# A change to a kernel

A Trainium2 kernel in raw Bass. Each change is traced through the code before it is run; then its result is given, and at the end why.

## The inputs

From the reference program:

~~~python
kernel_name = 'mk_adj_ffn_d1_adj_r2_a2bb0b'
_drawn_inputs = setup_inputs
def setup_inputs(seed: int=0):
    np.random.seed(seed)
    _w = jnp.asarray
    def _rec_inputs():
        import jax
        import jax.numpy as jnp
        _gk = jax.random.key(seed)
        x = -0.0002928 + 1 * jax.random.normal(jax.random.fold_in(_gk, 1), (2048, 256), jnp.float32)
        _w = (1.0 + jnp.arange(2048, dtype=jnp.float32)) ** (-0.5)
        _w = _w / _w.mean()
        _pij = jnp.clip(0.00195312 * _w[:, None] * _w[None, :], 0.0, 1.0)
        _a = jax.random.uniform(jax.random.fold_in(_gk, 2), (2048, 2048)) < _pij
        _a = jnp.logical_or(_a, jnp.eye(2048, dtype=bool))
        _af = _a.astype(jnp.float32)
        _af = _af * jax.random.uniform(jax.random.fold_in(_gk, 3), (2048, 2048), jnp.float32, 0.05, 1)
        adj = _af
        return (x, adj)
    x, adj = _rec_inputs()
    def _L0_gnn_setup():
        import jax, jax.numpy as jnp
        import numpy as np
        N = 4096
        DIN = 256
        DOUT = 256
        key = jax.random.key(seed)
        k1, k2, k3 = jax.random.split(key, 3)
        x = jax.random.normal(k1, (N, DIN), dtype=jnp.float32)
        adj = jax.random.uniform(k2, (N, N), dtype=jnp.float32)
        W = jax.random.normal(k3, (DIN, DOUT), dtype=jnp.float32) * (1.0 / np.sqrt(DIN))
        b = jnp.zeros((DOUT,), dtype=jnp.float32)
        return {'x': x, 'adj': adj, 'W': W, 'b': b}
    _L0_gnn_all = _L0_gnn_setup()
    _L0_gnn_in = {k: v for k, v in _L0_gnn_all.items() if k in ('W', 'b')}
    del _L0_gnn_all
    def _L0_ffn_setup():
        import jax, jax.numpy as jnp
        import numpy as np
        TOP_K = 2
        key = jax.random.key(seed)
        ks = jax.random.split(key, 4)
        B, S, D, H, E = (2, 2048, 256, 1024, 8)
        scale_in = 1.0 / np.sqrt(D)
        scale_h = 1.0 / np.sqrt(H)
        return {'x': jax.random.normal(ks[0], (B, S, D), dtype=jnp.float32), 'gate_w': jax.random.normal(ks[1], (D, E), dtype=jnp.float32) * scale_in, 'gate_b': jnp.zeros((E,), dtype=jnp.float32), 'w1': jax.random.normal(ks[2], (E, D, H), dtype=jnp.float32) * scale_in, 'b1': jnp.zeros((E, H), dtype=jnp.float32), 'w2': jax.random.normal(ks[3], (E, H, D), dtype=jnp.float32) * scale_h, 'b2': jnp.zeros((E, D), dtype=jnp.float32)}
    _L0_ffn_all = _L0_ffn_setup()
    _L0_ffn_in = {k: v for k, v in _L0_ffn_all.items() if k in ('gate_w', 'gate_b', 'w1', 'b1', 'w2', 'b2')}
    del _L0_ffn_all
    return {'x': x, 'adj': adj, 'L0_gnn_W': _L0_gnn_in['W'], 'L0_gnn_b': _L0_gnn_in['b'], 'L0_ffn_gate_w': _L0_ffn_in['gate_w'], 'L0_ffn_gate_b': _L0_ffn_in['gate_b'], 'L0_ffn_w1': _L0_ffn_in['w1'], 'L0_ffn_b1': _L0_ffn_in['b1'], 'L0_ffn_w2': _L0_ffn_in['w2'], 'L0_ffn_b2': _L0_ffn_in['b2']}
def setup_inputs(seed=0):
    import zlib
    import numpy as np
    out = dict(_drawn_inputs(seed))
    spreads = {'L0_gnn_b': (0.0, 0.1),
     'L0_ffn_gate_b': (0.0, 0.1),
     'L0_ffn_b1': (0.0, 0.296),
     'L0_ffn_b2': (0.0, 0.1)}
    factors = {}
    for name, (base, spread) in spreads.items():
        noise = np.random.default_rng([zlib.crc32(name.encode()), seed]).standard_normal(out[name].shape)
        drawn = base * np.exp(spread * noise) if base else spread * noise
        out[name] = jnp.asarray(drawn.astype(out[name].dtype))
    for name, factor in factors.items():
        out[name] = (out[name] * factor).astype(out[name].dtype)
    return out
~~~

## The kernel

This version passes the check below. Parts that the changes do not touch are left out, as marked.

~~~python
from contextlib import ExitStack
import concourse.bass as bass
from concourse import mybir
F32, F16, BF16 = mybir.dt.float32, mybir.dt.float16, mybir.dt.bfloat16
I32, U32 = mybir.dt.int32, mybir.dt.uint32
ACT, ALU, AX = mybir.ActivationFunctionType, mybir.AluOpType, mybir.AxisListType
P = 128
N, D, H, E, TOPK = 2048, 256, 1024, 8, 2
T = N // P
KD = D // P
HT = H // P
NT = TOPK * T + E - 1
REGION = N + P
EMPTY = E * REGION
ROW = D + E + 1
GATE0, IDCOL = D, D + E
EPS = 1e-5
XSCALE = 2.0 ** 11
EXPO_UNIT = 1 << 23
U = 4
EARLY = 4
ORDER = [0, 4, 1, 5, 2, 6, 3, 7, 8, 9, 10, 11, 12, 13, 14, 15]
BANKS = [0, 4, 0, 4, 1, 4, 1, 4, 0, 1, 4, 0, 1, 4, 0, 1]
HALF = [0, 0, 1, 0, 0, 0, 1, 0, 0, 0, 0, 0, 0, 0, 0, 0]
PREP = [0, 2, 1, 3, 4, 5, 6, 7]
RB = 3
LOOPS = NT // U
WCOLS = KD * H
def build(nc, t):
    ctx = ExitStack()
    with ctx:
        def sb(name, shape, dt=F32):
            return ctx.enter_context(nc.sbuf_tensor(name, shape, dt))
        def sem(name):
            return ctx.enter_context(nc.semaphore(name))
        arena = sb("arena", [P, T * N])
        x_all = sb("x_all", [P, T, D])
        Y = sb("Y", [P, T, D])
        stage = sb("stage", [P, 2, WCOLS])
        b2r = sb("b2r", [P, E, D])
        gnnb = sb("gnnb", [P, D])
        W = sb("W", [P, KD, D])
        gw = sb("gw", [P, KD, E])
        gb = sb("gb", [P, E])
        b1 = sb("b1", [P, E, HT])
        xn = sb("xn", [P, 2, D])
        xnT = sb("xnT", [P, 2, D])
        x1 = sb("x1", [P, 2, D])
        row = sb("row", [P, RB, ROW])
        red = sb("red", [P, 2, P])
        scratch = sb("scratch", [P, WCOLS // 2])
# ... lines 52 to 56 left out
        before = sb("before", [P, P], BF16)
        iota8 = sb("iota8", [P, E])
        eoff = sb("eoff", [P, E])
        tokid = sb("tokid", [P, T])
        iotat = sb("iotat", [P, NT])
        stats = sb("stats", [P, T, 6])
        mv = sb("mv", [P, T, 2])
        veps = sb("veps", [P, T])
        rstd = sb("rstd", [P, T])
# ... lines 66 to 89 left out
        ss = sb("ss", [P, E, 3])
# ... lines 91 to 94 left out
        sc = sb("sc", [P, E, 3], I32)
# ... lines 96 to 104 left out
        PS = ctx.enter_context(nc.psum_tensor("PS", [P, 8, 512], F32))
        halfwords = arena[:, :].bitcast(F16).rearrange("p (e w n) -> p e w n", e=E, w=2)
        w1v = halfwords[:, :, 0, :]
        w2v = halfwords[:, :, 1, :]
        def region(s):
            return PS[:, BANKS[s], HALF[s] * D:(HALF[s] + 1) * D]
        def turned(b):
            return PS[:, 2 + b, 0:D]
        def psum_Y(b):
            return PS[:, 4 + b, 0:D]
        def psum_sum(i):
            return PS[:, 6 + i % 2, 0:1]
        psum_norm, psum_rank = PS[:, 5, 0:3], PS[:, 7, 0:E]
        psum_logits, psum_count = PS[:, 6, 0:E], PS[:, 6, E:2 * E]
        def psum_h(h):
            return PS[:, h // 2, (h % 2) * P:(h % 2 + 1) * P]
        junk = scratch[:, :].bitcast(BF16)
        cmp = scratch[0:1, 0:2 * E * NT].rearrange("p (q e t) -> p q e t", q=2, e=E)
        xflat = x_all[:, :, :].rearrange("p t d -> p (t d)")
        yflat = Y[:, :, :].rearrange("p t d -> p (t d)")
        g = xflat[:, 0:2 * H].rearrange("p (b n) -> p b n", b=2)
        hs = xflat[:, 2 * H:4 * H].bitcast(F16).rearrange("p (b q n) -> p b q n", b=2, q=2)
# ... lines 127 to 131 left out
        lin = W[:, 0, :]
        tt = lin[0:1, 0:6 * NT].rearrange("p (q t) -> p q t", q=6)
        xs = nc.dram_tensor("xs", (EMPTY + P, ROW), F32).ap()
        out = t["out"]
        x_in, small_in, late_in = [sem("x_in0"), sem("x_in1")], sem("small_in"), sem("late_in")
        adj_in = [sem(f"adj_in{i}") for i in range(T)]
        w_in = [sem("w1_in"), sem("w2_in")]
        const_chain, consts = sem("const_chain"), sem("consts")
        dve_chain = sem("dve_chain")
        veps_ready, rstd_ready = sem("veps_ready"), sem("rstd_ready")
        xn_ready, xnT_psum, xnT_ready = sem("xn_ready"), sem("xnT_psum"), sem("xnT_ready")
        Y_psum, Y_ready = sem("Y_psum"), sem("Y_ready")
        red_ready, rowsum_ready = sem("red_ready"), sem("rowsum_ready")
        deg_ready, deg_pow, dinv_ready = sem("deg_ready"), sem("deg_pow"), sem("dinv_ready")
        agg_ready, lin_done, x1_ready, x1_stored = (
            sem("agg_ready"), sem("lin_done"), sem("x1_ready"), [sem("x1_stored0"), sem("x1_stored1")])
        veps2_ready, rstd2_ready = sem("veps2_ready"), sem("rstd2_ready")
        logits_psum, logits_read = sem("logits_psum"), sem("logits_read")
        cum_ready, rank_psum, rank_read = sem("cum_ready"), sem("rank_psum"), sem("rank_read")
        negm_ready, exp_ready = sem("negm_ready"), sem("exp_ready")
        row_hi, slot_ready, scattered = sem("row_hi"), sem("slot_ready"), sem("scattered")
        squares, norm_psum, norm_sum = sem("squares"), sem("norm_psum"), sem("norm_sum")
        scale_ready, hi_ready, lo_ready = sem("scale_ready"), sem("hi_ready"), sem("lo_ready")
        count_psum, tables, pads_in = sem("count_psum"), sem("tables"), sem("pads_in")
# ... lines 156 to 178 left out
            return u, j
        @block.sync
        def _(sp):
            for c in range(2):
                sp.dma_start(x_all[:, c * T // 2:(c + 1) * T // 2, :],
                             t["x"][:, c * T // 2:(c + 1) * T // 2, :]).then_inc(x_in[c], 16)
            for i in range(T):
                sp.dma_start(arena[:, i * N:(i + 1) * N], t["adjT"][i]).then_inc(adj_in[i], 16)
            sp.wait_ge(consts, 1)
            sp.dma_start(xs[EMPTY:EMPTY + P, :], pad[:, :]).then_inc(pads_in, 16)
            sp.dma_start(out[N:N + P, :], pad[:, 0:D]).then_inc(pads_in, 16)
            def load_expert(n):
                for q, src in enumerate(("w1", "w2")):
                    if n:
                        sp.wait_ge(lo_ready, 2 * n - 1 + q)
                    sp.dma_start(stage[:, q, :], t[src][PREP[n]]).then_inc(w_in[q], 16)
            load_expert(0)
            for s in range(T):
                sp.wait_ge(x1_ready, s + 1)
                i = ORDER[s]
                sp.dma_start(out[i * P:(i + 1) * P, :], x1[:, s % 2, :])\
                  .then_inc(x1_stored[s % 2], 16)
                if s % 2 == 0 and 2 <= s:
                    load_expert(s // 2)
            sp.wait_ge(tables, 1)
            for e in range(E):
                r = sp.value_load(ptab[0:1, e:e + 1], min_val=0, max_val=EMPTY - P)
                sp.dma_start(xs[bass.ds(r, P), :], pad[:, :]).then_inc(pads_in, 16)
            sp.wait_ge(pads_in, 16 * (E + 2))
            sp.wait_ge(scattered, 16 * TOPK * T)
            sp.wait_ge(agg_ready, T)
            def load_rows(u, j):
                if not (isinstance(u, int) and u == 0):
                    sp.wait_ge(added, (u - 1) * U * 16 + (j + 1) * 16)
                r = sp.value_load(rtab[0:1, bass.ds(u * U + j, 1)], min_val=0, max_val=EMPTY)
                sp.dma_start(xrow[:, j, :], xs[bass.ds(r, P), :]).then_inc(xrow_in[j], 16)
            tiles(load_rows)(sp)
        @block.gpsimd
        def _(pool):
            n = [0]
            def link(ins):
                n[0] += 1
                ins.then_inc(const_chain, 1)
                pool.wait_ge(const_chain, n[0])
            pool.memset(identf[:, :], 0.0)
            pool.memset(identh[:, :], 0.0)
# ... lines 225 to 241 left out
            iota(iotat[:, :], [[1, NT]], 0, 0)
            iota(pad[:, IDCOL:IDCOL + 1], [[0, 1]], N, 1).then_inc(consts, 1)
            def power(o, v):
                return pool.tensor_tensor(o, v, halves[:, 0:v.shape[1]], ALU.pow)
            pool.wait_ge(consts, 1)
            pool.wait_ge(veps_ready, 1)
            power(rstd[:, :], veps[:, :]).then_inc(rstd_ready, 1)
            for i in range(T):
                pool.wait_ge(deg_ready, i + 1)
                power(dpow[:, i:i + 1], dmax[:, i:i + 1]).then_inc(deg_pow, 1)
            for s in range(T + 2):
                if s < T:
                    pool.wait_ge(veps2_ready, s + 1)
                    power(rstd2[:, s % 2, :], veps2[:, s % 2, :]).then_inc(rstd2_ready, 1)
                if s >= 2:
                    pool.wait_ge(slot_ready, s - 1)
                    b = (s - 2) % RB
                    for k in range(TOPK):
                        pool.indirect_dma_start(
                            xs[:, :], bass.IndirectOffsetOnAxis(ap=slot[:, b, k:k + 1], axis=0),
                            row[:, b, :], None).then_inc(scattered, 16)
            for b in range(2):
                pool.wait_ge(x1_stored[b], 16 * T // 2)
            pool.wait_ge(pads_in, 16 * (E + 2))
            def add_rows(u, j):
                first = isinstance(u, int) and u == 0 and j == 0
                if not first:
                    pool.wait_ge(added, (u * U + j) * 16)
                    pool.sem_inc(pool_step, 1)
                pool.wait_ge(y_ready, u * U + j + 1)
                pool.sem_inc(pool_step, 1)
                pool.indirect_dma_start(
                    out[:, :], bass.IndirectOffsetOnAxis(ap=idu[:, j, :], axis=0),
                    yout[:, j % 2, :], None, compute_op=ALU.add).then_inc(added, 16)
            tiles(add_rows)(pool)
            pool.wait_ge(added, 16 * NT)
        @block.scalar
        def _(act):
            for dst, src in ((W, "W"), (gw, "gate_w"), (b1, "b1")):
                act.dma_start(dst[:, :, :], t[src]).then_inc(small_in, 16)
            for dst, src in ((gb, "gate_b"), (gnnb, "gnn_b")):
                act.dma_start(dst[:, :], t[src]).then_inc(small_in, 16)
            def copy_xnT(n):
                act.wait_ge(xnT_psum, n + 1)
                if n >= 2:
                    if n - 2 < T:
                        act.wait_ge(Y_psum, n - 1)
                    else:
                        act.wait_ge(logits_psum, n - T - 1)
                act.activation(xnT[:, n % 2, :], turned(n % 2), ACT.Copy).then_inc(xnT_ready, 1)
            def copy_Y(i):
                act.wait_ge(Y_psum, i + 1)
                act.wait_ge(dinv_ready, i + 1)
                act.activation(Y[:, i, :], psum_Y(i % 2), ACT.Copy, scale=dinv[:, i:i + 1])\
                   .then_inc(Y_ready, 1)
            for i in range(T + 2):
                if i < T:
                    copy_xnT(i)
                if i >= 2:
                    copy_Y(i - 2)
                if i == T // 2:
                    act.dma_start(b2r[:, :, :], t["b2"]).then_inc(late_in, 16)
            def square_sums(n):
                if n == 0:
                    act.wait_ge(small_in, 16 * 5)
                for q in range(2):
                    act.wait_ge(w_in[q], 16 * (n + 1))
                    if n or q:
                        act.wait_ge(squares, 3 * n + q)
                    act.activation(junk, stage[:, q, :], ACT.Square,
                                   accum_out=ss[:, n, q:q + 1]).then_inc(squares, 1)
                act.wait_ge(squares, 3 * n + 2)
                act.activation(junk[:, 0:HT], b1[:, PREP[n], :], ACT.Square,
                               accum_out=ss[:, n, 2:3]).then_inc(squares, 1)
            def hi_parts(n, need):
                e = PREP[n]
                act.wait_ge(scale_ready, n + 1)
                act.wait_ge(agg_ready, need)
                act.activation(w1v[:, e, 0:WCOLS], stage[:, 0, :], ACT.Copy,
                               scale=sc[:, e, 0:1].bitcast(F32)).then_inc(hi_ready, 1)
                act.activation(w2v[:, e, :].rearrange("p (h q d) -> p h q d", q=2, d=D)[:, :, 0, :],
                               stage[:, 1, :].rearrange("p (h d) -> p h d", d=D), ACT.Copy,
                               scale=sc[:, e, 1:2].bitcast(F32)).then_inc(hi_ready, 1)
            square_sums(0)
            for s in range(T + 2):
                if 1 <= s <= T:
                    copy_xnT(T + s - 1)
                    b = (s - 1) % 2
                    act.wait_ge(negm_ready, s)
                    act.activation(ex[:, b, :], lg[:, b, :], ACT.Exp, bias=negm[:, b, :],
                                   accum_out=sumex[:, b, :]).then_inc(exp_ready, 1)
                if s % 2 == 0 and s >= 2:
                    hi_parts(s // 2 - 1, min(s + 1, T))
                if s % 2 and 3 <= s < T:
                    square_sums(s // 2)
            def copy_xT(u, j):
                act.wait_ge(xT_psum, u * U + j + 1)
                act.sem_inc(act_step, 1)
                if not (isinstance(u, int) and u * U + j < 2):
                    act.wait_ge(h_psum, HT // 2 * (u * U + j - 1))
                    act.sem_inc(act_step, 1)
                act.activation(xT[:, j % 2, :], PS[:, 6 + j % 2, 0:D].bitcast(F16), ACT.Copy)\
                   .then_inc(xT_ready, 1)
            def gelus(u, j, rows=None):
                tau = u * U + j
                e = act.value_load(etab[0:1, bass.ds(tau, 1)], min_val=0, max_val=E - 1)
                for h in range(HT):
                    if h % 2 == 0:
                        act.wait_ge(h_psum, HT // 2 * tau + h // 2 + 1)
                        act.sem_inc(act_step, 1)
                    if h == 0 and not (isinstance(u, int) and tau < 2):
# ... lines 353 to 370 left out
        def _(dve):
            n = [0]
            def link(ins):
                n[0] += 1
                ins.then_inc(dve_chain, 1)
                dve.wait_ge(dve_chain, n[0])
            for i in range(T):
                if i % (T // 2) == 0:
                    dve.wait_ge(x_in[i // (T // 2)], 16)
                last = dve.bn_stats(stats[:, i, :], x_all[:, i, :])
            link(last)
            for i in range(T):
                last = dve.bn_aggr(mv[:, i, :], stats[:, i, :])
            link(last)
            dve.tensor_scalar(veps[:, :], mv[:, :, 1], EPS, None, ALU.add).then_inc(veps_ready, 1)
            dve.wait_ge(rstd_ready, 1)
            def degree(i):
                dve.wait_ge(rowsum_ready, i + 1)
                dve.tensor_copy(deg[:, i:i + 1], psum_sum(i))
                dve.tensor_scalar(dmax[:, i:i + 1], psum_sum(i), 2.0 ** -126, None,
                                  ALU.max).then_inc(deg_ready, 1)
            def inverse_root(i):
                dve.wait_ge(deg_pow, i + 1)
                dve.scalar_tensor_tensor(dinv[:, i:i + 1], deg[:, i:i + 1], 0.0,
                                         dpow[:, i:i + 1], ALU.is_gt, ALU.mult)\
                   .then_inc(dinv_ready, 1)
            for i in range(T + 2):
                if i < T:
                    if i >= 2:
                        dve.wait_ge(xnT_psum, i - 1)
                    dve.tensor_scalar(xn[:, i % 2, :], x_all[:, i, :], mv[:, i, 0:1],
                                      rstd[:, i:i + 1], ALU.subtract, ALU.mult)\
                       .then_inc(xn_ready, 1)
                    dve.wait_ge(adj_in[i], 16)
                    if i >= 2:
                        dve.wait_ge(rowsum_ready, i - 1)
                    dve.tensor_reduce(
                        red[:, i % 2, :],
                        arena[:, i * N:(i + 1) * N].rearrange("p (k c) -> p c k", k=T),
                        AX.X, ALU.add).then_inc(red_ready, 1)
                if 1 <= i <= T:
                    degree(i - 1)
                if i >= 2:
                    inverse_root(i - 2)
            dve.wait_ge(small_in, 16 * 5)
            def new_x(s):
                i, b = ORDER[s], s % 2
                dve.wait_ge(agg_ready, s + 1)
                if s == 0:
                    dve.wait_ge(dinv_ready, T)
                dve.scalar_tensor_tensor(lin, region(s), dinv[:, i:i + 1], gnnb[:, :],
                                         ALU.mult, ALU.add).then_inc(lin_done, 1)
                dve.wait_ge(lin_done, s + 1)
                if s >= 2:
                    dve.wait_ge(x1_stored[b], 16 * (s // 2))
                dve.scalar_tensor_tensor(x1[:, b, :], lin, 0.0, x_all[:, i, :],
                                         ALU.max, ALU.add).then_inc(x1_ready, 1)
                dve.wait_ge(x1_ready, s + 1)
                link(dve.bn_stats(stats2[:, b, :], x1[:, b, :]))
                link(dve.bn_aggr(mv2[:, b, :], stats2[:, b, :]))
                dve.tensor_scalar(veps2[:, b, :], mv2[:, b, 1:2], EPS, None, ALU.add)\
                   .then_inc(veps2_ready, 1)
            def normalise(s):
                b = s % 2
                dve.wait_ge(rstd2_ready, s + 1)
                dve.wait_ge(xnT_psum, T + s - 1)
                dve.tensor_scalar(xn[:, b, :], x1[:, b, :], mv2[:, b, 0:1], rstd2[:, b, :],
                                  ALU.subtract, ALU.mult).then_inc(xn_ready, 1)
                dve.wait_ge(xn_ready, T + s + 1)
                if s >= RB:
                    dve.wait_ge(scattered, 16 * TOPK * (s - RB + 1))
                words = row[:, s % RB, 0:D].bitcast(F16)
                dve.tensor_scalar(words[:, 0:D], xn[:, b, :], XSCALE, None, ALU.mult)\
                   .then_inc(row_hi, 1)
                dve.wait_ge(row_hi, s + 1)
                dve.scalar_tensor_tensor(words[:, D:2 * D], xn[:, b, :], XSCALE, words[:, 0:D],
                                         ALU.mult, ALU.subtract)
                dve.tensor_copy(row[:, s % RB, IDCOL:IDCOL + 1], tokid[:, ORDER[s]:ORDER[s] + 1])
            def choose(s):
                b = s % 2
                dve.wait_ge(logits_psum, s + 1)
                dve.tensor_tensor(lg[:, b, :], psum_logits, gb[:, :], ALU.add)\
                   .then_inc(logits_read, 1)
                dve.wait_ge(logits_read, s + 1)
                link(dve.max(top8[:, b, :], lg[:, b, :]))
                dve.tensor_scalar(negm[:, b, :], top8[:, b, 0:1], -1.0, None, ALU.mult)\
                   .then_inc(negm_ready, 1)
                link(dve.max_index(idx8[:, :], top8[:, b, :], lg[:, b, :]))
                link(dve.tensor_copy(idxf[:, :], idx8[:, 0:TOPK]))
                for k in range(TOPK):
                    last = dve.tensor_scalar(oh[:, b, k, :], iota8[:, :], idxf[:, k:k + 1], None,
                                             ALU.is_equal)
                link(last)
                link(dve.tensor_tensor(mask[:, b, :], oh[:, b, 0, :], oh[:, b, 1, :], ALU.add))
                dve.tensor_tensor(cum[:, s + 1, :], cum[:, s, :], mask[:, b, :], ALU.add)\
                   .then_inc(cum_ready, 1)
            def gates(s):
                b = s % 2
                dve.wait_ge(exp_ready, s + 1)
                link(dve.reciprocal(rsum[:, b, :], sumex[:, b, :]))
                dve.scalar_tensor_tensor(row[:, s % RB, GATE0:GATE0 + E], ex[:, b, :],
                                         rsum[:, b, :], mask[:, b, :], ALU.mult, ALU.mult)
            def slots(s):
                b = s % 2
                dve.wait_ge(rank_psum, s + 1)
                dve.tensor_tensor(base[:, :], psum_rank, eoff[:, :], ALU.add)\
                   .then_inc(rank_read, 1)
                dve.wait_ge(rank_read, s + 1)
                for k in range(TOPK):
                    last = dve.tensor_tensor_reduce(tmp8[:, k, :], oh[:, b, k, :], base[:, :],
                                                    1.0, 0.0, ALU.mult, ALU.add, slotf[:, k:k + 1])
                link(last)
                dve.tensor_copy(slot[:, s % RB, :], slotf[:, :]).then_inc(slot_ready, 1)
            def scales(n):
                e = PREP[n]
                dve.wait_ge(norm_psum, n + 1)
                link(dve.tensor_scalar(ntmp[:, :], psum_norm[:, 2:3], 2.0, None, ALU.mult))
                dve.tensor_copy(nsum[:, 0:2], psum_norm[:, 0:2])
                dve.scalar_tensor_tensor(nsum[:, 2:3], psum_norm[:, 0:1], 2.0 * D, ntmp[:, :],
                                         ALU.mult, ALU.add).then_inc(norm_sum, 1)
                dve.wait_ge(norm_sum, n + 1)
                link(dve.tensor_scalar(mexp[:, :], nsum[:, :].bitcast(I32), 24, None,
                                       ALU.logical_shift_right))
                dve.tensor_scalar(sc[:, e, :], mexp[:, :], -float(EXPO_UNIT),
                                  204.0 * EXPO_UNIT, ALU.mult, ALU.add).then_inc(scale_ready, 1)
                link(dve.tensor_scalar(inv[:, :], mexp[:, :], float(EXPO_UNIT),
                                       50.0 * EXPO_UNIT, ALU.mult, ALU.add))
                invf = inv[:, :].bitcast(F32)
                dve.tensor_scalar(inv1[:, e:e + 1], invf[:, 0:1], 1.0 / XSCALE, None, ALU.mult)
                dve.tensor_tensor(inv2[:, e:e + 1], invf[:, 1:2], invf[:, 2:3], ALU.mult)
            def lo_parts(n):
                e = PREP[n]
                w2 = w2v[:, e, :].rearrange("p (h q d) -> p h q d", q=2, d=D)
                outs = w1v[:, e, WCOLS:2 * WCOLS], w2[:, :, 1, :]
                his = w1v[:, e, 0:WCOLS], w2[:, :, 0, :]
                src = stage[:, 0, :], stage[:, 1, :].rearrange("p (h d) -> p h d", d=D)
                for q in range(2):
                    dve.wait_ge(hi_ready, 2 * n + q + 1)
                    dve.scalar_tensor_tensor(outs[q], src[q], sc[:, e, q:q + 1].bitcast(F32),
                                             his[q], ALU.mult, ALU.subtract).then_inc(lo_ready, 1)
            for s in range(T + 2):
                if s < T:
                    new_x(s)
                if 1 <= s <= T:
                    choose(s - 1)
                if s % 2 == 0 and s >= 2:
                    scales(s // 2 - 1)
                if s < T:
                    normalise(s)
                if 1 <= s <= T:
                    gates(s - 1)
                if s >= 2:
                    slots(s - 2)
                if s % 2 == 0 and s >= 2:
                    lo_parts(s // 2 - 1)
            dve.wait_ge(count_psum, 1)
            dve.tensor_scalar(tli[:, 0, :], psum_count, float(P - 1), None, ALU.add)
            link(dve.tensor_tensor(ptab[0:1, :], psum_count[0:1, :], eoff[0:1, :], ALU.add))
# ... lines 529 to 547 left out
            dve.tensor_scalar(etab[:, :], tt[:, 0, :], float(E - 1), None, ALU.min)
            dve.tensor_scalar(rtab[:, :], tt[:, 4, :], float(EMPTY), None, ALU.min)\
               .then_inc(tables, 1)
            dve.wait_ge(tables, 1)
            def split(u, j, halves_):
                tau = u * U + j
                e = dve.value_load(etab[0:1, bass.ds(tau, 1)], min_val=0, max_val=E - 1)
                s = sc[:, :, :].bitcast(F32)[:, bass.ds(e, 1), 2:3].rearrange("p a b -> p (a b)")
                half = H // 2
                for q in halves_:
                    cols = slice(q * half, (q + 1) * half)
                    dve.wait_ge(g_ready, HT * tau + (q + 1) * HT // 2)
                    dve.sem_inc(dve_step, 1)
                    if q == 0 and not (isinstance(u, int) and tau < 2):
                        dve.wait_ge(y_psum, tau - 1)
                        dve.sem_inc(dve_step, 1)
                    dve.tensor_scalar(hs[:, j % 2, 0, cols], g[:, j % 2, cols], s, None,
                                      ALU.mult).then_inc(h_hi, 1)
                    dve.wait_ge(h_hi, 2 * tau + q + 1)
                    dve.sem_inc(dve_step, 1)
                    dve.scalar_tensor_tensor(hs[:, j % 2, 1, cols], g[:, j % 2, cols], s,
                                             hs[:, j % 2, 0, cols], ALU.mult, ALU.subtract)\
                       .then_inc(h_split, 1)
# ... lines 571 to 609 left out
        def _(pe):
# ... lines 611 to 626 left out
            def rowsum(i):
                pe.wait_ge(red_ready, i + 1)
                if i >= 2:
                    pe.wait_ge(deg_ready, i - 1)
                pe.matmul(psum_sum(i), red[:, i % 2, :], onesf[:, 0:1], start=True,
                          stop=True).then_inc(rowsum_ready, 1)
            half = T // 2
            def adj_product(s, ks, first=False):
                i, r = ORDER[s], region(s)
                before_it = [p for p in range(s) if BANKS[p] == BANKS[s]]
                if before_it and not first:
                    pe.wait_ge(lin_done, before_it[-1] + 1)
                for k in ks:
                    if s == 0 or first:
                        pe.wait_ge(Y_ready, k + 1)
                    c = i * N + k * P
                    last = pe.matmul(r, arena[:, c:c + P], Y[:, k, :],
                                     start=(k == 0 and not (i < EARLY and i % 2)),
                                     stop=(k == T - 1), skip_group_check=True)
                if ks[-1] == T - 1:
                    last.then_inc(agg_ready, 1)
            def logits(s):
                pe.wait_ge(xnT_ready, T + s + 1)
                if s:
                    pe.wait_ge(logits_read, s)
                for k in range(KD):
                    last = pe.matmul(psum_logits, xnT[:, s % 2, k * P:(k + 1) * P], gw[:, k, :],
                                     start=(k == 0), stop=(k == KD - 1))
                last.then_inc(logits_psum, 1)
            def ranks(s):
                pe.wait_ge(cum_ready, s + 1)
                if s:
                    pe.wait_ge(rank_read, s)
                pe.matmul(psum_rank, before[:, :], mask[:, s % 2, :], start=True, stop=False)
                pe.matmul(psum_rank, onesb[:, :], cum[:, s, :], start=False, stop=True)\
                  .then_inc(rank_psum, 1)
            def norms(n):
                pe.wait_ge(squares, 3 * n + 3)
                if n:
                    pe.wait_ge(norm_sum, n)
                pe.matmul(psum_norm, onesf[:, :], ss[:, n, :], start=True, stop=True)\
                  .then_inc(norm_psum, 1)
            pe.wait_ge(consts, 1)
            pe.wait_ge(small_in, 16 * 5)
            early = [(ORDER.index(i), range(a, a + half // 2))
                     for i in range(EARLY) for a in (0, half // 2)]
# ... lines 673 to 678 left out
                    rowsum(i)
                if i > half:
                    adj_product(*early[i - half - 1], first=True)
            for s in range(T + 2):
                if s < T:
                    done = half if ORDER[s] < EARLY else 0
                    cuts = [done, done + (3 if not done else 1), done + (T - done) // 2, T]
                    adj_product(s, range(cuts[0], cuts[1]))
                if s % 2 and s >= 3:
                    norms((s - 3) // 2)
                if s < T:
                    adj_product(s, range(cuts[1], cuts[2]))
                if 1 <= s <= T:
                    transposes(T + s - 1)
                if s >= 2:
                    ranks(s - 2)
                if s < T:
                    adj_product(s, range(cuts[2], T))
                if 1 <= s <= T:
                    logits(s - 1)
            pe.wait_ge(logits_read, T)
            pe.matmul(psum_count, onesb[:, :], cum[:, T, :], start=True, stop=True)\
              .then_inc(count_psum, 1)
            pe.wait_ge(rank_read, T)
            pe.wait_ge(lo_ready, 2 * E)
            def expert(u, j):
                return pe.value_load(etab[0:1, bass.ds(u * U + j, 1)], min_val=0, max_val=E - 1)
# ... lines 706 to 771 left out
def kernel(**inputs):
# ... lines 773 to 792 left out
    t = {k[:-3]: nc.dram_tensor(k, v.shape, F32, kind="ExternalInput").ap()
         for k, v in arrays.items()}
    t["out"] = nc.dram_tensor("y_out", (N + P, D), F32, kind="ExternalOutput").ap()
# ... lines 796 to 799 left out
~~~

## The check

Each version is built for the chip and then run in the instruction-level simulator with its race detector on. The run must end, and the outputs must be finite and agree with the reference within bounds. A version can fail by a data race, a semaphore race, a deadlock, NaN or inf, wrong values, a read of memory that it has not written, or a refusal by the build. The simulator fills memory that was never written with NaN and refuses most reads of bytes that still belong to an earlier tile.

## Change 1, to the kernel above

~~~diff
--- before.py
+++ after.py
@@ -23,6 +23,7 @@
 BANKS = [0, 4, 0, 4, 1, 4, 1, 4, 0, 1, 4, 0, 1, 4, 0, 1]
 HALF = [0, 0, 1, 0, 0, 0, 1, 0, 0, 0, 0, 0, 0, 0, 0, 0]
 PREP = [0, 2, 1, 3, 4, 5, 6, 7]
+XG = 4
 RB = 3
 LOOPS = NT // U
 WCOLS = KD * H
@@ -34,9 +35,8 @@
         def sem(name):
             return ctx.enter_context(nc.semaphore(name))
         arena = sb("arena", [P, T * N])
-        x_all = sb("x_all", [P, T, D])
         Y = sb("Y", [P, T, D])
-        stage = sb("stage", [P, 2, WCOLS])
+        stage = sb("stage", [P, 2, 2, WCOLS])
         b2r = sb("b2r", [P, E, D])
         gnnb = sb("gnnb", [P, D])
         W = sb("W", [P, KD, D])
@@ -45,6 +45,7 @@
         b1 = sb("b1", [P, E, HT])
         xn = sb("xn", [P, 2, D])
         xnT = sb("xnT", [P, 2, D])
+        nmr = sb("nmr", [P, T])
         x1 = sb("x1", [P, 2, D])
         row = sb("row", [P, RB, ROW])
         red = sb("red", [P, 2, P])
@@ -120,7 +121,8 @@
             return PS[:, h // 2, (h % 2) * P:(h % 2 + 1) * P]
         junk = scratch[:, :].bitcast(BF16)
         cmp = scratch[0:1, 0:2 * E * NT].rearrange("p (q e t) -> p q e t", q=2, e=E)
-        xflat = x_all[:, :, :].rearrange("p t d -> p (t d)")
+        xflat = stage[:, 0, :, :].rearrange("p q n -> p (q n)")
+        x_all = xflat.rearrange("p (t d) -> p t d", d=D)
         yflat = Y[:, :, :].rearrange("p t d -> p (t d)")
         g = xflat[:, 0:2 * H].rearrange("p (b n) -> p b n", b=2)
         hs = xflat[:, 2 * H:4 * H].bitcast(F16).rearrange("p (b q n) -> p b q n", b=2, q=2)
@@ -133,12 +135,14 @@
         tt = lin[0:1, 0:6 * NT].rearrange("p (q t) -> p q t", q=6)
         xs = nc.dram_tensor("xs", (EMPTY + P, ROW), F32).ap()
         out = t["out"]
-        x_in, small_in, late_in = [sem("x_in0"), sem("x_in1")], sem("small_in"), sem("late_in")
+        x_in = [sem(f"x_in{g}") for g in range(XG)]
+        small_in, late_in = sem("small_in"), sem("late_in")
+        again_in = [sem("again_in0"), sem("again_in1")]
         adj_in = [sem(f"adj_in{i}") for i in range(T)]
-        w_in = [sem("w1_in"), sem("w2_in")]
+        w_in = [[sem("w1_in0"), sem("w2_in0")], [sem("w1_in1"), sem("w2_in1")]]
         const_chain, consts = sem("const_chain"), sem("consts")
         dve_chain = sem("dve_chain")
-        veps_ready, rstd_ready = sem("veps_ready"), sem("rstd_ready")
+        veps_ready, rstd_ready, nmr_ready = sem("veps_ready"), sem("rstd_ready"), sem("nmr_ready")
         xn_ready, xnT_psum, xnT_ready = sem("xn_ready"), sem("xnT_psum"), sem("xnT_ready")
         Y_psum, Y_ready = sem("Y_psum"), sem("Y_ready")
         red_ready, rowsum_ready = sem("red_ready"), sem("rowsum_ready")
@@ -179,27 +183,41 @@
             return u, j
         @block.sync
         def _(sp):
-            for c in range(2):
-                sp.dma_start(x_all[:, c * T // 2:(c + 1) * T // 2, :],
-                             t["x"][:, c * T // 2:(c + 1) * T // 2, :]).then_inc(x_in[c], 16)
+            G = T // XG
             for i in range(T):
+                if i < XG:
+                    sp.dma_start(x_all[:, i * G:(i + 1) * G, :],
+                                 t["x"][:, i * G:(i + 1) * G, :]).then_inc(x_in[i], 16)
                 sp.dma_start(arena[:, i * N:(i + 1) * N], t["adjT"][i]).then_inc(adj_in[i], 16)
+            sp.dma_start(b2r[:, :, :], t["b2"]).then_inc(late_in, 16)
             sp.wait_ge(consts, 1)
             sp.dma_start(xs[EMPTY:EMPTY + P, :], pad[:, :]).then_inc(pads_in, 16)
             sp.dma_start(out[N:N + P, :], pad[:, 0:D]).then_inc(pads_in, 16)
-            def load_expert(n):
-                for q, src in enumerate(("w1", "w2")):
-                    if n:
-                        sp.wait_ge(lo_ready, 2 * n - 1 + q)
-                    sp.dma_start(stage[:, q, :], t[src][PREP[n]]).then_inc(w_in[q], 16)
-            load_expert(0)
+            def load_weights(n, q):
+                if n == 1:
+                    sp.wait_ge(xn_ready, T)
+                if n >= 2:
+                    sp.wait_ge(lo_ready, 2 * (n - 2) + q + 1)
+                sp.dma_start(stage[:, (n + 1) % 2, q, :], t[("w1", "w2")[q]][PREP[n]])\
+                  .then_inc(w_in[n % 2][q], 16)
+            def load_x(s):
+                sp.dma_start(x1[:, s % 2, :], t["x"][:, ORDER[s], :]).then_inc(again_in[s % 2], 16)
+            load_x(0)
+            load_x(1)
+            for n in range(2):
+                for q in range(2):
+                    load_weights(n, q)
             for s in range(T):
                 sp.wait_ge(x1_ready, s + 1)
                 i = ORDER[s]
                 sp.dma_start(out[i * P:(i + 1) * P, :], x1[:, s % 2, :])\
                   .then_inc(x1_stored[s % 2], 16)
-                if s % 2 == 0 and 2 <= s:
-                    load_expert(s // 2)
+                if s >= 1 and s + 1 < T:
+                    sp.wait_ge(x1_stored[(s + 1) % 2], 16 * ((s + 1) // 2))
+                    sp.wait_ge(xn_ready, T + s)
+                    load_x(s + 1)
+                if s >= 2 and s // 2 + 1 < E:
+                    load_weights(s // 2 + 1, s % 2)
             sp.wait_ge(tables, 1)
             for e in range(E):
                 r = sp.value_load(ptab[0:1, e:e + 1], min_val=0, max_val=EMPTY - P)
@@ -244,9 +262,12 @@
             def power(o, v):
                 return pool.tensor_tensor(o, v, halves[:, 0:v.shape[1]], ALU.pow)
             pool.wait_ge(consts, 1)
-            pool.wait_ge(veps_ready, 1)
-            power(rstd[:, :], veps[:, :]).then_inc(rstd_ready, 1)
+            G = T // XG
             for i in range(T):
+                if i < XG:
+                    pool.wait_ge(veps_ready, i + 1)
+                    power(rstd[:, i * G:(i + 1) * G], veps[:, i * G:(i + 1) * G])\
+                        .then_inc(rstd_ready, 1)
                 pool.wait_ge(deg_ready, i + 1)
                 power(dpow[:, i:i + 1], dmax[:, i:i + 1]).then_inc(deg_pow, 1)
             for s in range(T + 2):
@@ -294,46 +315,52 @@
                 act.wait_ge(dinv_ready, i + 1)
                 act.activation(Y[:, i, :], psum_Y(i % 2), ACT.Copy, scale=dinv[:, i:i + 1])\
                    .then_inc(Y_ready, 1)
+            def normalise_x(i):
+                act.wait_ge(nmr_ready, i // (T // XG) + 1)
+                if i >= 2:
+                    act.wait_ge(xnT_psum, i - 1)
+                act.activation(xn[:, i % 2, :], x_all[:, i, :], ACT.Identity,
+                               bias=nmr[:, i:i + 1], scale=rstd[:, i:i + 1]).then_inc(xn_ready, 1)
+            normalise_x(0)
             for i in range(T + 2):
+                if i + 1 < T:
+                    normalise_x(i + 1)
                 if i < T:
                     copy_xnT(i)
                 if i >= 2:
                     copy_Y(i - 2)
-                if i == T // 2:
-                    act.dma_start(b2r[:, :, :], t["b2"]).then_inc(late_in, 16)
-            def square_sums(n):
-                if n == 0:
-                    act.wait_ge(small_in, 16 * 5)
-                for q in range(2):
-                    act.wait_ge(w_in[q], 16 * (n + 1))
-                    if n or q:
-                        act.wait_ge(squares, 3 * n + q)
-                    act.activation(junk, stage[:, q, :], ACT.Square,
-                                   accum_out=ss[:, n, q:q + 1]).then_inc(squares, 1)
-                act.wait_ge(squares, 3 * n + 2)
-                act.activation(junk[:, 0:HT], b1[:, PREP[n], :], ACT.Square,
-                               accum_out=ss[:, n, 2:3]).then_inc(squares, 1)
-            def hi_parts(n, need):
+            def square_sum(n, q):
+                act.wait_ge(w_in[n % 2][q], 16 * (n // 2 + 1))
+                if n or q:
+                    act.wait_ge(squares, 3 * n + q)
+                act.activation(junk, stage[:, (n + 1) % 2, q, :], ACT.Square,
+                               accum_out=ss[:, n, q:q + 1]).then_inc(squares, 1)
+                if q == 1:
+                    act.wait_ge(squares, 3 * n + 2)
+                    act.activation(junk[:, 0:HT], b1[:, PREP[n], :], ACT.Square,
+                                   accum_out=ss[:, n, 2:3]).then_inc(squares, 1)
+            def hi_part(n, q):
                 e = PREP[n]
+                w2 = w2v[:, e, :].rearrange("p (h q d) -> p h q d", q=2, d=D)
+                outs = w1v[:, e, 0:WCOLS], w2[:, :, 0, :]
+                src = (stage[:, (n + 1) % 2, 0, :],
+                       stage[:, (n + 1) % 2, 1, :].rearrange("p (h d) -> p h d", d=D))
                 act.wait_ge(scale_ready, n + 1)
-                act.wait_ge(agg_ready, need)
-                act.activation(w1v[:, e, 0:WCOLS], stage[:, 0, :], ACT.Copy,
-                               scale=sc[:, e, 0:1].bitcast(F32)).then_inc(hi_ready, 1)
-                act.activation(w2v[:, e, :].rearrange("p (h q d) -> p h q d", q=2, d=D)[:, :, 0, :],
-                               stage[:, 1, :].rearrange("p (h d) -> p h d", d=D), ACT.Copy,
-                               scale=sc[:, e, 1:2].bitcast(F32)).then_inc(hi_ready, 1)
-            square_sums(0)
-            for s in range(T + 2):
-                if 1 <= s <= T:
+                act.wait_ge(agg_ready, min(2 * n + 2 + q, T))
+                act.activation(outs[q], src[q], ACT.Copy,
+                               scale=sc[:, e, q:q + 1].bitcast(F32)).then_inc(hi_ready, 1)
+            act.wait_ge(small_in, 16 * 5)
+            for s in range(T + 1):
+                if s >= 1:
                     copy_xnT(T + s - 1)
+                if s < T:
+                    square_sum(s // 2, s % 2)
+                if s >= 1:
                     b = (s - 1) % 2
                     act.wait_ge(negm_ready, s)
                     act.activation(ex[:, b, :], lg[:, b, :], ACT.Exp, bias=negm[:, b, :],
                                    accum_out=sumex[:, b, :]).then_inc(exp_ready, 1)
-                if s % 2 == 0 and s >= 2:
-                    hi_parts(s // 2 - 1, min(s + 1, T))
-                if s % 2 and 3 <= s < T:
-                    square_sums(s // 2)
+                    hi_part((s - 1) // 2, (s - 1) % 2)
             def copy_xT(u, j):
                 act.wait_ge(xT_psum, u * U + j + 1)
                 act.sem_inc(act_step, 1)
@@ -374,16 +401,22 @@
                 n[0] += 1
                 ins.then_inc(dve_chain, 1)
                 dve.wait_ge(dve_chain, n[0])
-            for i in range(T):
-                if i % (T // 2) == 0:
-                    dve.wait_ge(x_in[i // (T // 2)], 16)
-                last = dve.bn_stats(stats[:, i, :], x_all[:, i, :])
-            link(last)
-            for i in range(T):
-                last = dve.bn_aggr(mv[:, i, :], stats[:, i, :])
-            link(last)
-            dve.tensor_scalar(veps[:, :], mv[:, :, 1], EPS, None, ALU.add).then_inc(veps_ready, 1)
-            dve.wait_ge(rstd_ready, 1)
+            G = T // XG
+            def statistics(g):
+                dve.wait_ge(x_in[g], 16)
+                for i in range(g * G, (g + 1) * G):
+                    last = dve.bn_stats(stats[:, i, :], x_all[:, i, :])
+                link(last)
+                for i in range(g * G, (g + 1) * G):
+                    last = dve.bn_aggr(mv[:, i, :], stats[:, i, :])
+                link(last)
+                dve.tensor_scalar(veps[:, g * G:(g + 1) * G], mv[:, g * G:(g + 1) * G, 1], EPS,
+                                  None, ALU.add).then_inc(veps_ready, 1)
+            def shift(g):
+                part = slice(g * G, (g + 1) * G)
+                dve.wait_ge(rstd_ready, g + 1)
+                dve.scalar_tensor_tensor(nmr[:, part], mv[:, part, 0], -1.0, rstd[:, part],
+                                         ALU.mult, ALU.mult).then_inc(nmr_ready, 1)
             def degree(i):
                 dve.wait_ge(rowsum_ready, i + 1)
                 dve.tensor_copy(deg[:, i:i + 1], psum_sum(i))
@@ -394,13 +427,10 @@
                 dve.scalar_tensor_tensor(dinv[:, i:i + 1], deg[:, i:i + 1], 0.0,
                                          dpow[:, i:i + 1], ALU.is_gt, ALU.mult)\
                    .then_inc(dinv_ready, 1)
+            statistics(0)
+            shift(0)
             for i in range(T + 2):
                 if i < T:
-                    if i >= 2:
-                        dve.wait_ge(xnT_psum, i - 1)
-                    dve.tensor_scalar(xn[:, i % 2, :], x_all[:, i, :], mv[:, i, 0:1],
-                                      rstd[:, i:i + 1], ALU.subtract, ALU.mult)\
-                       .then_inc(xn_ready, 1)
                     dve.wait_ge(adj_in[i], 16)
                     if i >= 2:
                         dve.wait_ge(rowsum_ready, i - 1)
@@ -408,8 +438,12 @@
                         red[:, i % 2, :],
                         arena[:, i * N:(i + 1) * N].rearrange("p (k c) -> p c k", k=T),
                         AX.X, ALU.add).then_inc(red_ready, 1)
+                if i + 1 < XG:
+                    statistics(i + 1)
                 if 1 <= i <= T:
                     degree(i - 1)
+                if 1 <= i < XG:
+                    shift(i)
                 if i >= 2:
                     inverse_root(i - 2)
             dve.wait_ge(small_in, 16 * 5)
@@ -421,9 +455,8 @@
                 dve.scalar_tensor_tensor(lin, region(s), dinv[:, i:i + 1], gnnb[:, :],
                                          ALU.mult, ALU.add).then_inc(lin_done, 1)
                 dve.wait_ge(lin_done, s + 1)
-                if s >= 2:
-                    dve.wait_ge(x1_stored[b], 16 * (s // 2))
-                dve.scalar_tensor_tensor(x1[:, b, :], lin, 0.0, x_all[:, i, :],
+                dve.wait_ge(again_in[b], 16 * (s // 2 + 1))
+                dve.scalar_tensor_tensor(x1[:, b, :], lin, 0.0, x1[:, b, :],
                                          ALU.max, ALU.add).then_inc(x1_ready, 1)
                 dve.wait_ge(x1_ready, s + 1)
                 link(dve.bn_stats(stats2[:, b, :], x1[:, b, :]))
@@ -436,16 +469,18 @@
                 dve.wait_ge(xnT_psum, T + s - 1)
                 dve.tensor_scalar(xn[:, b, :], x1[:, b, :], mv2[:, b, 0:1], rstd2[:, b, :],
                                   ALU.subtract, ALU.mult).then_inc(xn_ready, 1)
+            def split_row(s):
+                b = s % 2
                 dve.wait_ge(xn_ready, T + s + 1)
                 if s >= RB:
                     dve.wait_ge(scattered, 16 * TOPK * (s - RB + 1))
                 words = row[:, s % RB, 0:D].bitcast(F16)
                 dve.tensor_scalar(words[:, 0:D], xn[:, b, :], XSCALE, None, ALU.mult)\
                    .then_inc(row_hi, 1)
+                dve.tensor_copy(row[:, s % RB, IDCOL:IDCOL + 1], tokid[:, ORDER[s]:ORDER[s] + 1])
                 dve.wait_ge(row_hi, s + 1)
                 dve.scalar_tensor_tensor(words[:, D:2 * D], xn[:, b, :], XSCALE, words[:, 0:D],
                                          ALU.mult, ALU.subtract)
-                dve.tensor_copy(row[:, s % RB, IDCOL:IDCOL + 1], tokid[:, ORDER[s]:ORDER[s] + 1])
             def choose(s):
                 b = s % 2
                 dve.wait_ge(logits_psum, s + 1)
@@ -498,31 +533,34 @@
                 invf = inv[:, :].bitcast(F32)
                 dve.tensor_scalar(inv1[:, e:e + 1], invf[:, 0:1], 1.0 / XSCALE, None, ALU.mult)
                 dve.tensor_tensor(inv2[:, e:e + 1], invf[:, 1:2], invf[:, 2:3], ALU.mult)
-            def lo_parts(n):
+            def lo_part(n, q):
                 e = PREP[n]
                 w2 = w2v[:, e, :].rearrange("p (h q d) -> p h q d", q=2, d=D)
                 outs = w1v[:, e, WCOLS:2 * WCOLS], w2[:, :, 1, :]
                 his = w1v[:, e, 0:WCOLS], w2[:, :, 0, :]
-                src = stage[:, 0, :], stage[:, 1, :].rearrange("p (h d) -> p h d", d=D)
-                for q in range(2):
-                    dve.wait_ge(hi_ready, 2 * n + q + 1)
-                    dve.scalar_tensor_tensor(outs[q], src[q], sc[:, e, q:q + 1].bitcast(F32),
-                                             his[q], ALU.mult, ALU.subtract).then_inc(lo_ready, 1)
-            for s in range(T + 2):
-                if s < T:
-                    new_x(s)
-                if 1 <= s <= T:
-                    choose(s - 1)
-                if s % 2 == 0 and s >= 2:
-                    scales(s // 2 - 1)
-                if s < T:
-                    normalise(s)
-                if 1 <= s <= T:
-                    gates(s - 1)
+                src = (stage[:, (n + 1) % 2, 0, :],
+                       stage[:, (n + 1) % 2, 1, :].rearrange("p (h d) -> p h d", d=D))
+                dve.wait_ge(hi_ready, 2 * n + q + 1)
+                dve.scalar_tensor_tensor(outs[q], src[q], sc[:, e, q:q + 1].bitcast(F32),
+                                         his[q], ALU.mult, ALU.subtract).then_inc(lo_ready, 1)
+            for s in range(T):
+                new_x(s)
                 if s >= 2:
                     slots(s - 2)
-                if s % 2 == 0 and s >= 2:
-                    lo_parts(s // 2 - 1)
+                if s >= 1:
+                    choose(s - 1)
+                normalise(s)
+                if s % 2:
+                    scales(s // 2)
+                split_row(s)
+                if s >= 1:
+                    gates(s - 1)
+                if 1 <= s < T - 1:
+                    lo_part((s - 1) // 2, (s - 1) % 2)
+            slots(T - 2)
+            choose(T - 1)
+            gates(T - 1)
+            slots(T - 1)
             dve.wait_ge(count_psum, 1)
             dve.tensor_scalar(tli[:, 0, :], psum_count, float(P - 1), None, ALU.add)
             link(dve.tensor_tensor(ptab[0:1, :], psum_count[0:1, :], eoff[0:1, :], ALU.add))
@@ -548,6 +586,8 @@
             dve.tensor_scalar(etab[:, :], tt[:, 0, :], float(E - 1), None, ALU.min)
             dve.tensor_scalar(rtab[:, :], tt[:, 4, :], float(EMPTY), None, ALU.min)\
                .then_inc(tables, 1)
+            for q in range(2):
+                lo_part(E - 1, q)
             dve.wait_ge(tables, 1)
             def split(u, j, halves_):
                 tau = u * U + j
@@ -679,13 +719,13 @@
                     rowsum(i)
                 if i > half:
                     adj_product(*early[i - half - 1], first=True)
-            for s in range(T + 2):
+            for s in range(T + 1):
                 if s < T:
                     done = half if ORDER[s] < EARLY else 0
-                    cuts = [done, done + (3 if not done else 1), done + (T - done) // 2, T]
+                    cuts = [done, done + (3 if not done else 1), T - 4, T]
                     adj_product(s, range(cuts[0], cuts[1]))
-                if s % 2 and s >= 3:
-                    norms((s - 3) // 2)
+                if s % 2 == 0 and s >= 2:
+                    norms(s // 2 - 1)
                 if s < T:
                     adj_product(s, range(cuts[1], cuts[2]))
                 if 1 <= s <= T:
@@ -694,8 +734,9 @@
                     ranks(s - 2)
                 if s < T:
                     adj_product(s, range(cuts[2], T))
-                if 1 <= s <= T:
+                if s >= 1:
                     logits(s - 1)
+            ranks(T - 1)
             pe.wait_ge(logits_read, T)
             pe.matmul(psum_count, onesb[:, :], cum[:, T, :], start=True, stop=True)\
               .then_inc(count_psum, 1)
~~~

### Trace

**Step 1. The diff, hunk by hunk.**
- `XG = 4` is added.
- `x_all` is dropped as a tensor; `stage` grows to `[P, 2, 2, WCOLS]`; `nmr [P, T]` is new.
- `xflat` and `x_all` become views of `stage[:, 0]`, so `g` and `hs` live there too.
- Semaphores: four `x_in`, two `again_in`, four `w_in`, `nmr_ready`.
- SP: x comes in four groups, b2 moves here, `load_weights(n, q)` uses slot `(n + 1) % 2`, and `load_x(s)` refills `x1`.
- Pool: `rstd` is computed in four groups.
- ACT: `normalise_x` takes over `xn`; `square_sum` and `hi_part` run once per s.
- DVE: `statistics`, `shift`, an in-place `x1`, `split_row` cut off from `normalise`, `lo_part` per half, and a new loop order with `slots(s - 2)` before `normalise(s)`.
- PE: `T + 1` trips, `norms` on even s, cut at `T - 4`, `ranks(T - 1)` after the loop.

**Step 2. Space and views.** WCOLS = 2·1024 = 2048, so `stage[:, 0]` holds 4096 floats = T·D. `x_all` gave back 16384 bytes per partition, `stage` took 16384, and `nmr` adds 64. The growth is small.

**Step 3. Can weights land on x too early?** Expert 0 goes to slot 1, which holds no x. Expert PREP[1] = 2 goes to slot 0 behind `sp.wait_ge(xn_ready, T)`. The first 16 increments come from ACT. DVE's first one follows `dinv_ready, T` and `agg_ready`, which need all `Y_ready` from ACT. The `bn_stats` reads precede `veps_ready`, then `rstd_ready`, `nmr_ready` and `xn_ready`. That wait closes both readers.

**Step 4. Start-up progress.** `statistics(0)` gives `veps_ready` 1, Pool gives `rstd_ready` 1, and `shift(0)` gives `nmr_ready` 1. Pool's trip 1 needs `deg_ready` 1, given by `degree(0)` on DVE trip 1, just before `shift(1)`. Trip 3: `degree(2)` comes before `shift(3)`, and `statistics(3)` was on trip 2. ACT needs group 1 at `normalise_x(4)`, on its trip 3. `normalise_x(i)` waits `xnT_psum` i - 1 before reusing `xn[i % 2]`, so transpose i - 2 has read it. The prelude of PE is left out in part. No cycle is visible.

**Step 5. `x1` refilled by DMA.** `load_x(2)` on SP trip 1 waits `x1_stored[0]` 16 (store 0) and `xn_ready` 17 (`normalise(0)`, the last reader of x1 tile 0). Middle trip s = 8: buffer 1, stores 1, 3, 5, 7, so 16·4; the code has 16·(9 // 2) = 64. Last: s = 14 loads tile 15 after 16·7. DVE waits `again_in[b]` at 16·(s // 2 + 1). Each parity has one load in flight, so the counts are exact.

**Step 6. Weight loads.** SP at s loads (s // 2 + 1, s % 2). For s = 2 it waits `lo_ready` 1, from `lo_part(0, 0)` on DVE trip 1. For s = 13 it loads (7, 1), waiting `lo_ready` 12, from DVE trip 12. ACT squares (n, q) at s = 2n + q, two trips after the load is issued. `w_in[n % 2][q]` is waited at 16·(n // 2 + 1), with the previous load of that semaphore already consumed.

**Step 7. Overwriting adjacency.** Expert e covers arena rows 2e and 2e + 1. `hi_part(n, q)` waits `agg_ready` 2n + 2 + q. Expert PREP[2] = 1: row 2 is position 4, needing 5 against 6; row 3 is position 6, needing 7 against 7. PREP[0]: row 1 needs 3 and gets 3. PREP[7] needs 15 and 16 and gets 16, 16. Closed by `min(2 * n + 2 + q, T)`.

**Step 8. Norms and deadlock.** DVE trip 1 stops in `scales(0)` for `norms(0)` on PE trip 2. PE needs `lin_done` 1 and `squares` 3 before it; ACT issues the third square on trip 1, ahead of `Exp` and `hi_part`. At the end `scales(7)` on DVE trip 15 needs PE trip 16's first instruction, and ACT trip 15 squares before it waits for `scale_ready`. `slots(14)`, `choose(15)`, `gates(15)`, `slots(15)` match PE trip 16 and `ranks(T - 1)`. Progress holds.

**Step 9. `g` and `hs` over slot 0.** `lo_part(7, q)` reads slot 0 after `tables`. ACT writes `g` only after `h_psum`, and PE passes `pe.wait_ge(lo_ready, 2 * E)` before the expert work. That line closes it.

**Step 10. Reused routing buffers.** `choose(s - 1)` rewrites `mask` and `oh` of tile s - 3. `slots(s - 3)` waited that tile's `rank_psum` one trip earlier, and `gates(s - 3)` its exponentials. Clean.

**Step 11. What does the `scattered` wait count now?** Pool runs `power(rstd2...)` for s, then `pool.wait_ge(slot_ready, s - 1)`, then two scatters of tile s - 2, each `.then_inc(scattered, 16)`, with no wait between tiles. DVE waits `dve.wait_ge(scattered, 16 * TOPK * (s - RB + 1))` before rewriting `row[:, s % RB]`.

In the old order `normalise(s)`, with this wait inside, preceded `slots(s - 2)`. At the wait for s = 3 only `slot_ready` 1 had been given, so only tile 0's two scatters existed: 32 increments at most, and the wait asks for 32. It was a full total.

In the new order trip 3 runs `new_x(3)`, `slots(1)`, `choose(2)`, `normalise(3)`, `scales(1)`, `split_row(3)`. `slots(1)` raises `slot_ready` to 2. `normalise(3)` waits `rstd2_ready` 4, and the instruction after that on Pool is the scatter of tile 1. At `split_row(3)` up to 64 increments may be in flight, and the wait still asks for 32.

**Step 12. Does anything else order tile 0's scatters before tile 1's?** Pool's queue only issues them in order. The Trainium skill's DMA page states that DMAs are not ordered by sharing a queue, and that two in flight on one semaphore can let a wait pass on the later one's early engine completions. Nothing printed makes Pool wait for `scattered` between tiles, and DVE has not waited for it before s = 3. So 32 may be made of part of tile 0 and part of tile 1.

What follows is a write of `words[:, 0:D]` into `row[:, 0, :]`, which tile 0's scatter may still be reading. The same holds for s = 4 (64 asked, 96 possible) up to s = 15 (416 asked, 448 possible). SP's final wait is for the total and is sound.

**Step 13. Remaining places.** `late_in` still receives one increment of 16. `ACT.Identity` takes per-partition SBUF bias and scale, which is legal for that engine. `cuts` gives 8, 9, 12, 16 or 0, 3, 12, 16, covering every k. `split_row` keeps its `row_hi` wait between its two halves.

**Step 14. Weighing.** The double use of slot 0, the refilled `x1` and the halved weight passes are each closed by a printed wait. The `scattered` wait is not: moving `slots` ahead of it lets another tile's increments meet it from trip 3 on. The semaphore race comes first, as the ambiguous wait precedes the row overwrite it would permit. The forecast is that the race detector reports a wait that different increments can meet; the remaining chance is that it treats the scatters of one queue as ordered.

Verdict before the run: it fails with a semaphore race (chance of passing: 17 in 100).

### Result

The version failed with a semaphore race.

~~~text
SemaphoreRace: DVE (I-2526) waits for semaphore $160 scattered >= 32, which can be met by Pool (I-579) (incremented it to 16), Pool (I-582) (incremented it to 32) and also by Pool (I-588) (incremented it to 48), Pool (I-591) (incremented it to 64): on hardware the wait may pass after either.
~~~

## Trying a fix

Step 11 found this fault: DVE (I-2526) is the wait for 32 at s = 3; Pool (I-579) and (I-582) scatter tile 0, (I-588) and (I-591) tile 1. A repair must keep tile 1's increments behind tile 0's total; one Pool wait does so for every tile.

~~~diff
--- before.py
+++ after.py
@@ -277,4 +277,6 @@
                 if s >= 2:
                     pool.wait_ge(slot_ready, s - 1)
+                    if s >= 3:
+                        pool.wait_ge(scattered, 16 * TOPK * (s - 2))
                     b = (s - 2) % RB
                     for k in range(TOPK):
~~~

Pool trip s has issued s - 2 tiles, so its new wait asks for their full total. Later increments are ordered after those that DVE counts, from 32 at s = 3 to 416 at s = 15. The wait depends only on scatters already issued, so it adds no cycle, and it uses no new semaphore or space. The order of `slots` stays. The remaining risk is a second fault in the large change that this message hid. Chance of passing: 85 in 100.

The patched version passed the check.

The pass confirms that scatters of two tiles meeting one count were the fault, and that no second one lay behind it in the check; it was not run on a chip. The patch cures it with more order than needed: a tile's scatters wait for the previous tile's, though their row slots differ, so the overlap that the new order opened is given up. "A repair must keep tile 1's increments behind tile 0's total" is too strong: counting them apart would do.

## Why change 1 failed

A wait on a DMA count says which transfers have landed only if the count is the full total of all that can have been issued, or if later increments are ordered after the wait or after those it counted. The DMA page of the Trainium skill gives the ground: each of up to 16 engines posts its own +1, and DMAs on one queue need not finish in order.

Before the change `normalise(s)` held this wait and ran ahead of `slots(s - 2)`, so Pool could not yet issue the next tile. Run on hardware, rows of tile 0 in `xs` could come out wrong (not run).

The trace in hindsight. The forecast was right, and steps 11 and 12 decided it. Their counts hold when recounted: s = 4 asks 64 with 96 possible, and s = 15 asks 416 with 448 possible. The arena positions, `lo_ready` 12 and the `x1_stored` totals also hold. Step 4 leaned on a partly left-out PE prelude and step 9 on partly left-out expert code. The result settles the doubt in step 14: the checker does not treat the increments of these scatters of one queue as ordered. The patched version keeps every line of the change and adds one wait on Pool, so the closings in steps 3 to 10 stand in that run.

To carry over. When a reordering lets a producer issue one more DMA before a wait on a shared DMA semaphore, recount the increments possible at that wait: if they exceed the awaited total, and nothing orders the extra ones after the counted ones, the wait no longer names which DMA has landed.
